# A change to a kernel

A Trainium2 kernel in raw Bass. Each change is traced through the code before it is run; then its result is given, and at the end why.

## The inputs

From the reference program:

~~~python
kernel_name = 'mk_cond_seq_d2_seqx_r2_6e005e'
~~~

The reference program's inputs, by name, type and shape:

~~~text
x: float32 [2, 2048, 512]
cond_1024: float32 [2, 512]
mask_BxSxSx11_ik0: int32 [2, 2048, 2048, 11]
L0_cond_Wq: float32 [512, 512]
L0_cond_bq: float32 [512]
L0_cond_Wk: float32 [512, 512]
L0_cond_bk: float32 [512]
L0_cond_Wv: float32 [512, 512]
L0_cond_bv: float32 [512]
L0_cond_Wo: float32 [512, 512]
L0_cond_bo: float32 [512]
L0_cond_Wln1: float32 [512, 1024]
L0_cond_bln1: float32 [1024]
L0_cond_Wln2: float32 [512, 1024]
L0_cond_bln2: float32 [1024]
L0_cond_W1: float32 [512, 2048]
L0_cond_b1: float32 [2048]
L0_cond_W2: float32 [2048, 512]
L0_cond_b2: float32 [512]
L1_cond_W_self: float32 [512, 1024]
L1_cond_b_self: float32 [512]
L1_cond_w_bias: float32 [11]
L1_cond_b_bias: float32 []
L1_cond_Wq: float32 [2, 512, 512]
L1_cond_bq: float32 [2, 512]
L1_cond_Wk: float32 [2, 512, 512]
L1_cond_bk: float32 [2, 512]
L1_cond_Wout: float32 [2, 16, 32, 512]
L1_cond_bout: float32 [2, 512]
~~~

## The kernel

This version passes the check below. Parts that the changes do not touch are left out, as marked.

~~~python
from contextlib import ExitStack
import numpy as np
import concourse.bass as bass
from concourse import mybir
F32 = mybir.dt.float32
F32R = mybir.dt.float32r
I32 = mybir.dt.int32
ALU = mybir.AluOpType
ACT = mybir.ActivationFunctionType
AX = mybir.AxisListType
B, S, D = 2, 2048, 512
H, HD = 16, 32
FF = 4 * D
NK = D // 128
# ... lines 15 to 19 left out
CH = 512
NCH = S // CH
NC8 = B * NCH
NF = FF // 128
NQ = NC8 * NF
NT = B * S // 128
NU = B * (H // 4) * NCH
# ... lines 27 to 30 left out
LINE = 512
# ... lines 32 to 63 left out
        self.bank, self.before = {}, {}
# ... lines 65 to 77 left out
        self.before[what] = self.uses[-4] if len(self.uses) > 3 else None
        self.uses.append(what)
class Front:
    def __init__(self, nc, sems, which, xin, hf, hp, parts, turned, s_parts, shared):
        self.parts, self.turned, self.s_parts = parts, turned, s_parts
        self.pe, self.act, self.dve, self.pool = nc.tensor, nc.scalar, nc.vector, nc.gpsimd
        self.which, self.xin, self.hf, self.hp = which, xin, hf, hp
        self.ps, self.ident, self.sc1, self.mhalf, self.bst, self.mv, self.ve, self.rstd, self.s_ssv, self.s_mh = shared
        self.first = NC8 * which
        (self.s_x, self.s_stats, self.s_aggr, self.s_var, self.s_rstd, self.s_norm, self.s_turn, self.s_hf, self.s_hi,
         self.s_lo) = sems
    def dve_stats(self, ci, ts):
        dve, c = self.dve, self.first + ci
# ... lines 91 to 97 left out
    def pool_rstd(self, ci):
        pool, s, c = self.pool, ci % 2, self.first + ci
# ... lines 100 to 103 left out
        pool.tensor_tensor(self.rstd[:, s, :], self.ve[:, s, :], self.mhalf[:, :], ALU.pow).then_inc(self.s_rstd, 1)
    def dve_scale(self, ci, ts):
        dve, s = self.dve, ci % 2
        dve.wait_ge(self.s_rstd, self.first + ci + 1)
        for t in ts:
            dve.tensor_scalar(self.xin[:, t, :], self.xin[:, t, :], self.mv[:, s, t, 0:1], self.rstd[:, s, t:t + 1],
                              ALU.subtract, ALU.mult).then_inc(self.s_norm, 1)
    def pe_turn(self, ci, k, bank):
        pe, c = self.pe, self.first + ci
        q = NK * c + k
        pe.wait_ge(self.s_norm, NK * (c + 1))
        if q >= NK:
            pe.wait_ge(self.s_hf, q - 1)
        for t in range(NK):
            m = pe.transpose(self.ps[:, bank, 128 * t:128 * t + 128], self.xin[:, t, 128 * k:128 * k + 128],
# ... lines 119 to 125 stand in the diff
        eng.wait_ge(self.s_turn, NK * c)
        for pb, fb in pairs:
            eng.dma_start(self.parts[32 * fb:32 * fb + 32, :, pb, :],
                          self.xin[32 * pb:32 * pb + 32, :, :].rearrange("i t (k f) -> i (t k) f", f=128)
                          [:, :, 32 * fb:32 * fb + 32]).then_inc(self.s_parts, 16)
    def dve_square(self, ci, k):
        dve = self.dve
        dve.wait_ge(self.s_parts, self.part_count(ci))
        dve.transpose(self.turned[:, k, :].rearrange("p (t s) -> p t s", t=NK),
                      self.parts[:, :, :, :].rearrange("p (t k) b f -> p t k (b f)", k=NK)[:, :, k, :]
                      ).then_inc(self.s_turn, 1)
    def act_turn(self, ci, k, bank=None):
        act, q, w, b = self.act, NK * (self.first + ci) + k, self.which, ci // NCH
        act.wait_ge(self.s_turn, q + 1)
        act.wait_ge(self.s_ssv, 3 * w + 3)
        if q >= 2:
            act.wait_ge(self.s_lo, q - 1)
        src = self.turned[:, k, :] if bank is None else self.ps[:, bank, :]
        act.activation(self.hf[:, k % 2, :], src, ACT.Identity, bias=self.sc1[:, w, 1, k, b:b + 1],
                       scale=self.sc1[:, w, 0, k, b:b + 1]).then_inc(self.s_hf, 1)
    def dve_turn(self, ci, k):
        dve, q, hp, hf = self.dve, NK * (self.first + ci) + k, self.hp[ci % 2], self.hf[:, k % 2, :]
        dve.wait_ge(self.s_hf, q + 1)
        dve.tensor_copy(hp[:, 0, k, :], hf).then_inc(self.s_hi, 1)
        dve.wait_ge(self.s_hi, q + 1)
        dve.tensor_tensor(hp[:, 1, k, :], hf, hp[:, 0, k, :].bitcast(F32), ALU.subtract).then_inc(self.s_lo, 1)
def program(nc, a):
    pe, act, dve, pool, sp = nc.tensor, nc.scalar, nc.vector, nc.gpsimd, nc.sync
    qk_d = nc.dram_tensor("qk_d", [B, 4, D, S], F32, kind="Internal").ap()
# ... lines 155 to 160 stand in the diff
    def row(name, n=D):
        return a[name].rearrange("(a n) -> a n", a=1).broadcast_to([128, n])
    def ktiles(v):
        return v.rearrange("(k p) n -> p k n", p=128)
    with ExitStack() as ctx:
        cursor = [(nc.sbuf_base + 31) // 32 * 32]
        def sem(name):
            return ctx.enter_context(nc.semaphore(name))
        def up(n, to):
            return (n + to - 1) // to * to
        def place(name, shape, at, dt=F32):
            return nc.alloc_sbuf_tensor_at(name, list(shape), dt, offset=at)
        def take(name, shape, dt=F32):
            size = 4 * int(np.prod(shape[1:]))
            at = up(cursor[0], LINE if size > LINE else 32)
            cursor[0] = at + up(size, 32)
            return place(name, shape, at, dt)
        ps = ctx.enter_context(nc.psum_tensor("ps", [128, 8, 512], F32))
        ident = take("ident", [128, 128])
# ... lines 180 to 185 left out
        base = up(cursor[0], LINE)
# ... lines 187 to 190 left out
        fsems = [sem(n) for n in ("s_x", "s_stats", "s_aggr", "s_var", "s_rstd", "s_norm", "s_turn", "s_hf", "s_hi", "s_lo")]
        shared = (ps, ident, sc1, mhalf, bst, mv, ve, rstd, s_ssv, s_mh)
        ring = Ring()
        top = nc.sbuf_top // LINE * LINE
        wln = place("wln", [128, 2, NK, 2 * D], top - 32768)
        ksb = [place("ks0", [128, 4, S], top - 32768, F32R), None]
        qsb = take("qs", [128, 3, 4, CH], F32R)
# ... lines 198 to 205 left out
        hpa1 = take("hpa1", [128, 2, NK, CH], F32R)
        hpa0 = take("hpa0", [128, 2, NK, CH], F32R)
        xina, hfa = take("xina", [128, NK, D]), take("hfa", [128, 2, CH])
        wtmp = take("wtmpa", [128, 4, D])
        wqkv = [take("w" + n, [128, 2, NK, D], F32R) for n in "qkv"]
        st = take("st", [128, 8, CH], F32R)
        vst = take("vst", [128, 4, D])
        pad = take("pad", [128, CH])
        ssT = take("ssT", [128, 2, D])
        cond4 = take("cond4", [128, NK, 32])
        s_parts = sem("s_parts")
        fa = Front(nc, fsems, 0, xina, hfa, [hpa0, hpa1], None, None, s_parts, shared)
        s_cz = sem("s_cz")
# ... lines 219 to 222 left out
        s_kd = [sem(f"s_kd{i}") for i in range(2)]
# ... lines 224 to 231 left out
        pt = take("pt", [128, 2 * ACCS + RING, 4, CH])
        hole = up(cursor[0], LINE)
        cursor[0] = hole + 2048
        accv = take("accv", [128, 2, CH])
        accs = take("accs", [128, 2, CH])
# ... lines 237 to 239 left out
        wtmpo = place("wtmpo", [128, NK, D], top - 24576)
        wo = place("wo", [128, 2, NK, D], top - 16384, F32R)
        s_vq = [sem(f"s_vq{i}") for i in range(4)]
# ... lines 243 to 251 left out
        def pe_ss_row(i, half):
            pe.wait_ge(s_cz, 2)
# ... lines 254 to 259 left out
        def act_ss_row(i):
            act.wait_ge(s_ssp, 3 * i + 1)
            act.activation(ssT[:, 0, :], ps[:, 7, :], ACT.Copy).then_inc(s_sst, 1)
# ... lines 263 to 265 left out
        def pe_ss_turn(i):
            pe.wait_ge(s_sst, 2 * i + 2)
            for n in range(2 * NK):
                c0 = 128 * (n % NK)
                m = pe.transpose(ps[:, 6 + n // NK, c0:c0 + 128], ssT[:, n // NK, c0:c0 + 128], ident[:, :])
            m.then_inc(s_ssp, 1)
        def dve_cond():
            dve.memset(cond4[:, :, :], 0.0).then_inc(s_cz, 1)
            dve.wait_ge(s_cz, 1)
            dve.wait_ge(s_sml[0], 32)
            dve.tensor_copy(cond4[:, :, 0:B], condT[:, :, :]).then_inc(s_cz, 1)
# ... lines 277 to 287 left out
        def pe_early(step):
            if step == 64:
                return
            if step == 65:
                pe.wait_ge(s_nm, 1)
                pe.transpose(ps[0:16, 6, 0:128], nm[:, :], ident[:, :]).then_inc(s_nt, 1)
# ... lines 294 to 297 left out
            if n == 0:
                pe.wait_ge(s_qd[v], 64)
                pe.wait_ge(s_kd[0], 96)
# ... lines 301 to 304 left out
            pe.matmul(ps[:, 6 + u % 2, :], qsb[:, v, hq // 4, 128 * (hq % 4):128 * (hq % 4) + 128],
                      ksb[0][:, hq // 4, CH * kc:CH * kc + CH], start=True, stop=True).then_inc(s_mm, 1)
# ... lines 307 to 335 left out
        def pe_bank_free(what):
# ... lines 337 to 340 left out
            kind, n = ring.before[what]
            if kind == "max":
                pe.wait_ge(s_mr, n + 1)
            elif kind == "row":
# ... lines 345 to 347 left out
        def pe_max(u):
# ... lines 349 to 351 left out
            if n == 0:
                pe.wait_ge(s_qd[v % 3], 64 * (v // 3 + 1))
                pe.wait_ge(s_kd[w % 2], 96 * (w // 2 + 1))
            pe_bank_free(("max", u))
            pe.matmul(ps[:, ring.bank["max", u], :], qsb[:, v % 3, hq // 4, 128 * (hq % 4):128 * (hq % 4) + 128],
                      ksb[w % 2][:, hq // 4, CH * kc:CH * kc + CH], start=True, stop=True).then_inc(s_mm, 1)
        def pe_row(v):
            pe.wait_ge(s_nm, v + 1)
            pe_bank_free(("row", v))
            pe.transpose(ps[0:16, ring.bank["row", v], 0:128], nm[:, :], ident[:, :]).then_inc(s_nt, 1)
# ... lines 362 to 368 left out
        def load_k(eng, w, r, half):
            b, f, part = w // 4, 128 * (w % 4) + 64 * half, (2, 3, 2)[r]
            eng.dma_start(ksb[w % 2][32 * r:32 * r + 32, 2 * half:2 * half + 2, :].bitcast(F32),
                         qk_d[b, part, f:f + 64, :].rearrange("(h e) s -> e h s", e=HD)).then_inc(s_kd[w % 2], 16)
        def load_q(eng, v):
            w, qc = divmod(v, NCH)
            b, f = w // 4, 128 * (w % 4)
            for r, part in enumerate((0, 0, 1)):
                eng.dma_start(qsb[32 * r:32 * r + 32, v % 3, :, :].bitcast(F32),
                             qk_d[b, part, f:f + 128, CH * qc:CH * qc + CH].rearrange("(h e) s -> e h s", e=HD)
                             ).then_inc(s_qd[v % 3], 16)
            eng.dma_start(qsb[96:98, v % 3, :, :].bitcast(F32),
                          ksb[int(v > 2)][98:100, :, 0:CH].bitcast(F32)).then_inc(s_qd[v % 3], 16)
# ... lines 382 to 448 left out
        def act_split(n, dst, src, landed, count):
            act.wait_ge(landed, count)
            act.activation(dst, src, ACT.Copy).then_inc(s_wh, 1)
# ... lines 452 to 540 left out
        def pool_qkv():
# ... lines 542 to 548 left out
            for ci in range(NC8 - 1):
                fa.pool_rstd(ci + 1)
                if ci == 1:
                    pool.wait_ge(s_ssv, 6)
                    pool.wait_ge(s_ssp, 6)
                    pool.dma_start(ksb[0][96:128, :, :].bitcast(F32).rearrange("p h (c n) -> p (h c) n", n=CH),
                                   pad[96:128, :].unsqueeze(1).to_broadcast([32, 16, CH])).then_inc(s_pad, 16)
                    pool.dma_start(qsb[96:128, :, :, :].bitcast(F32).rearrange("p s h n -> p (s h) n"),
                                   pad[96:128, :].unsqueeze(1).to_broadcast([32, 12, CH])).then_inc(s_pad, 16)
        def sp_load_x(ci):
            if ci:
                sp.wait_ge(fa.s_turn, NK * ci)
            sp.dma_start(fa.xin[:, :, :],
                         x_d[CH * ci:CH * ci + CH, :].rearrange("(t p) d -> p t d", p=128)).then_inc(fa.s_x, 16)
        def sp_load_v(w, i):
            sp.dma_start(vq[:, 4 * i:4 * i + 4, :], v_d[w][:, 4 * i:4 * i + 4, :]).then_inc(s_vq[i], 16)
        def sp_qkv():
# ... lines 566 to 570 left out
            sp.dma_start(ident[:, :], a["c_ident"]).then_inc(s_ident, 16)
# ... lines 572 to 585 left out
            for ci in range(NC8):
                b, c = divmod(ci, NCH)
                for j in range(12):
                    if ci == NC8 - 1 and j == 4:
# ... lines 590 to 592 left out
                        sp.wait_ge(fa.s_turn, NK * NC8)
# ... lines 594 to 601 left out
                    if j < 8:
                        u = 8 * ci + j
                        for x, done in ((0, s_qh), (1, s_ql)):
                            r = 2 * (u % 4) + x
                            sp.wait_ge(done, u + 1)
                            sp.dma_start(qk_d[b, 2 * (j // 4) + x, 128 * (j % 4):128 * (j % 4) + 128,
                                              CH * c:CH * c + CH], st[:, r, :].bitcast(F32)).then_inc(s_qst[r], 16)
# ... lines 609 to 624 left out
        def pe_scores(g, hh):
            v, kt = divmod(g, 16)
            w, n = v // NCH, 4 * g + hh
            if kt == 0 and hh == 0:
                pe.wait_ge(s_qd[v % 3], 64 * (v // 3 + 1))
                pe.wait_ge(s_kd[w % 2], 96 * (w // 2 + 1))
# ... lines 631 to 642 left out
        def pe_values(g):
            v, kt = divmod(g, 16)
            pe.wait_ge(s_exp, 4 * g + 4)
            if kt % 4 == 0:
                pe.wait_ge(s_vq[kt // 4], 16 * (v // NCH + 1))
# ... lines 648 to 728 left out
        def act_values(v):
# ... lines 730 to 732 left out
            act.activation(accv[:, v % 2, :], ps[:, 7, :], ACT.Copy).then_inc(s_accv, 1)
# ... lines 734 to 796 left out
        def pool_merge(v):
            whole = dma_count(v, 1, dma_tiles(v, 1)[-1]) + (16 if v < NU - 2 else 0)
            pool.wait_ge(s_dma[1], whole)
# ... lines 800 to 881 left out
        at2 = at1 + 65536
# ... lines 883 to 887 left out
        hfb = take("hfb", [128, 2, CH])
        hpb0 = take("hpb0", [128, 2, NK, CH], F32R)
        b1c = take("b1c", [128, NF])
        after_f = cursor[0]
        boB = place("boB", [128, D], hole)
        wtb = place("wtb", [128, 3, D], after_w - 16384)
# ... lines 894 to 896 left out
        aT = place("aT", [128, 4, 2, D], base + 16384, F32R)
        ao5 = place("ao5", [128, 5, D], base + 32768)
        assert cursor[0] <= top - 16384
        cursor[0] = after_f
        hpb1 = take("hpb1", [128, 2, NK, CH], F32R)
        partsb = place("partsb", [128, NK * NK, 4, 32], top - 10240)
        fb = Front(nc, fsems, 1, xinb, hfb, [hpb0, hpb1], partsb, xinb, s_parts, shared)
        s_a3 = [sem(f"s_a3{i}") for i in range(3)]
        s_a8 = s_a3 + s_vq + [s_kd[0]]
# ... lines 906 to 909 left out
        def ff_part(n):
            c0, k = divmod(n, 8)
            if k < 4:
                return w1[:, c0, 0, k, :], w1[:, c0, 1, k, :]
            return w2[:, c0, 0, k - 4, :], w2[:, c0, 1, k - 4, :]
# ... lines 915 to 928 left out
        def sp_ff_weights(n):
            c0, k = divmod(n, 8)
            if k < 4:
                src = ktiles(a["W1"])[:, k, 512 * c0:512 * c0 + 512]
            else:
                src = ktiles(a["W2"])[:, 4 * c0 + k - 4, :]
# ... lines 935 to 955 left out
        def sp_load_x2(ci):
            sp.dma_start(fb.xin[:, :, :],
                         x2_d[CH * ci:CH * ci + CH, :].rearrange("(t p) d -> p t d", p=128)).then_inc(fb.s_x, 16)
        def sp_out():
# ... lines 960 to 962 left out
            for t in range(NT):
                if t + 2 < NT:
                    sp_load_residual(t + 2)
                if t and t + 7 < NT:
# ... lines 967 to 981 left out
        def pe_out_tile(t):
# ... lines 983 to 985 left out
            if 16 <= t < 20:
# ... lines 987 to 989 left out
                fb.pe_turn(0, t - 16, (3, 7)[t % 2])
# ... lines 991 to 1000 left out
        def pe_out():
            for t in range(1, NT):
                pe_out_tile(t)
        def act_out_turn(t):
# ... lines 1005 to 1009 left out
            act.activation(aT[:, t % 4, 0, :], ao_slot(t), ACT.Copy).then_inc(s_oh, 1)
        def act_out():
            act_out_turn(2)
            for t in range(NT):
                if t + 3 < NT:
# ... lines 1015 to 1017 left out
                if 16 <= t < 20:
                    fb.act_turn(0, t - 16, (3, 7)[t % 2])
# ... lines 1020 to 1023 left out
        def dve_out():
            dve_out_turn(2)
            for t in range(NT):
                if t + 3 < NT:
# ... lines 1028 to 1037 left out
                if t in (8, 9):
                    fb.dve_stats(0, (2 * t - 16, 2 * t - 15))
                if t in (10, 11):
                    fb.dve_scale(0, (2 * t - 20, 2 * t - 19))
                if 16 <= t < 20:
                    fb.dve_turn(0, t - 16)
        def pool_out():
            pool.wait_ge(s_bias, 64)
            for t in range(NT):
                if t == 6:
                    pool_values(NU - 1)
                if t == 10:
                    fb.pool_rstd(0)
                pool.wait_ge(s_x3[t % 5], 16 * (t // 5 + 1))
                pool.tensor_tensor(x2[:, t % 5, :], x2[:, t % 5, :], boB[:, :], ALU.add).then_inc(s_ob, 1)
        def out_over(eng):
            eng.wait_ge(s_om, NT)
            eng.wait_ge(s_oo, NT)
            eng.wait_ge(s_wlo, 24)
            eng.wait_ge(s_bias, 80)
            eng.wait_ge(fb.s_lo, NK * (fb.first + 1))
            for j in range(5):
                eng.wait_ge(s_x2[j], 16 * ((NT - 1 - j) // 5 + 1))
        b2B = take("b2B", [128, D])
        g32 = take("g32", [128, 3, CH])
        gp = take("gp", [128, 2, 2, CH], F32R)
        res = take("res", [128, 4, D])
        after_res = up(cursor[0], LINE)
        wtf = take("wtf", [128, 4, D])
        s_f1, s_g, s_gh, s_gl, s_f2, s_rb, s_ro = (sem(n) for n in (
# ... lines 1068 to 1073 stand in the diff
        wkT = [home(f"wkT{d}", at1 + 16384 * (d + 1)) for d in range(2)]
        wqT = [home(f"wqT{d}", at1 + 16384 * (d + 1) + 8192) for d in range(2)]
        woT0 = home("woT0", at2)
        wn = place("wn", [128, NK, 520], at2 + 8192)
        ww = [home(f"ww{d}", at1 + 49152 + 8192 * d) for d in range(2)]
        woT = [woT0, wcT]
        x40 = place("x40", [NB, D], nc.sbuf_top - 2048)
        spot, spots = [0], ((at2 + 65536, 28672), (after_res, 9056))
        def early(name, *shape, dt=F32):
            n = (4 * int(np.prod(shape[1:])) + 31) // 32 * 32
            if spot[0] < spots[0][1] < spot[0] + n:
                spot[0] = spots[0][1]
            at = spot[0]
            spot[0] += n
            at = spots[0][0] + at if at < spots[0][1] else spots[1][0] + at - spots[0][1]
            return place(name, shape, at, dt)[(slice(None),) * len(shape)]
# ... lines 1090 to 1104 left out
        (s_xT, s_xTc, s_nz, s_nzm, s_nzb, s_prep, s_qt, s_qtc, s_kvm, s_kv, s_rowm, s_rhi,
         s_rlo, s_khm, s_kh, s_wwm, s_wwa, s_wwd, s_ggm, s_ggh, s_ggl, s_vwm, s_vw, s_wvh, s_wvl) = (
            sem(n) for n in ("s_xT", "s_xTc", "s_nz", "s_nzm", "s_nzb", "s_prep",
                             "s_qt", "s_qtc", "s_kvm", "s_kv", "s_rowm", "s_rhi", "s_rlo", "s_khm", "s_kh", "s_wwm",
                             "s_wwa", "s_wwd", "s_ggm", "s_ggh", "s_ggl", "s_vwm", "s_vw", "s_wvh", "s_wvl"))
        NSMALL = 14
        LAST = NC8 - 1
        def pe_ff1(q):
            ci, f = divmod(q, NF)
            hp, r = fb.hp[ci % 2], q % 2
            if f == 0:
                pe.wait_ge(fb.s_lo, NK * (fb.first + ci + 1))
# ... lines 1117 to 1125 left out
        def pe_ff2(q):
# ... lines 1127 to 1130 left out
            for t in range(4):
                if f == 0 and ci:
                    pe.wait_ge(s_ro, 4 * (ci - 1) + t + 1)
# ... lines 1134 to 1145 left out
        def pe_graph_start(f):
            if f == 1:
                pe.wait_ge(fb.s_lo, NK * (fb.first + NC8))
                pe.wait_ge(s_x40, 32)
                for k in range(NK):
                    m = pe.transpose(ps[:, 6, NB * k:NB * k + NB], x40[0:NB, 128 * k:128 * k + 128], ident[0:NB, 0:NB])
                m.then_inc(s_xT, 1)
            elif f == 2:
                pe.wait_ge(s_nz, 2)
                pe.matmul(ps[:, 7, 0:NB], nz40[:, 1:2].to_broadcast([NB, 128]), ident[0:NB, 0:NB],
# ... lines 1156 to 1185 left out
        def pe_ff():
            pe.wait_ge(s_accs, NU)
            pe_ff1(0)
            for q in range(NQ):
                if q == 0:
                    pe.wait_ge(s_oo, NT)
# ... lines 1192 to 1197 left out
        def act_rows(i, bank, w):
# ... lines 1199 to 1201 left out
            act.activation(rt[:, 0, 0:w].bitcast(F32R), ps[0:4, bank, 0:w], ACT.Copy).then_inc(s_rhi, 1)
        def act_graph_start(f):
            if f == 1:
                act.wait_ge(s_xT, 1)
                act.activation(xT40.rearrange("p k n -> p (k n)"), ps[:, 6, 0:NK * NB], ACT.Copy).then_inc(s_xTc, 1)
            elif f in (7, 8):
                act_rows(f - 7, 14 - f, D)
        def act_ff():
            act.wait_ge(s_ol, NT)
            act.wait_ge(s_bias, 80)
            for q in range(NQ + 1):
# ... lines 1213 to 1219 left out
                if q:
                    ci, f = divmod(q - 1, NF)
                    if 9 <= f < 13 and ci + 1 < NC8:
                        fb.act_turn(ci + 1, f - 9)
# ... lines 1224 to 1241 left out
        def dve_rows(i, b, bank, c0, w):
# ... lines 1243 to 1249 left out
            dve.scalar_tensor_tensor(out=rows[0:4, b, c0:c0 + w], in0=hi, scalar=sel[:, 0:1], in1=lo, op0=ALU.mult,
# ... lines 1251 to 1263 left out
        def dve_graph_start(f):
# ... lines 1265 to 1274 left out
                dve.tensor_copy(qtT, ps[:, 7, 0:8].rearrange("p (n b) -> p n b", b=2)).then_inc(s_qtc, 1)
                dve.wait_ge(s_nzb, 1)
                dve.wait_ge(s_qtc, 1)
                dve.tensor_tensor(
                    kvt.rearrange("p k (b n) -> p k b n", b=B),
                    nzb.rearrange("p (b n) -> p b n", b=B).unsqueeze(1).to_broadcast([128, NK, B, NG]),
                    qtT.unsqueeze(3).to_broadcast([128, NK, B, NG]), ALU.mult).then_inc(s_kv, 1)
                dve.wait_ge(s_kv, 1)
                dve.wait_ge(s_small, 16 * NSMALL)
                dve.tensor_tensor(kvt, kvt, colb[:, 0, :].unsqueeze(2).to_broadcast([128, NK, NB]),
                                  ALU.add).then_inc(s_kv, 1)
                dve.wait_ge(s_kv, 2)
                dve.wait_ge(s_kvm, 1)
                dve.tensor_tensor(kvT, kvt, ps[:, 6, 0:NK * NB].rearrange("p (k n) -> p k n", n=NB),
                                  ALU.add).then_inc(s_kv, 1)
# ... lines 1290 to 1295 stand in the diff
            dve_gelu(0)
            for q in range(NQ):
                ci, f = divmod(q, NF)
                if ci + 1 < NC8:
                    if f == 3:
                        fb.dve_stats(ci + 1, range(NK))
# ... lines 1302 to 1307 stand in the diff
                    if f == 9 and ci:
                        dve.wait_ge(s_f1, NF * ci)
                    fb.dve_turn(ci + 1, f - 9)
                if q < 12:
                    dve_ff_weights(8 + 2 * q)
                    dve_ff_weights(9 + 2 * q)
                if f == NF - 1:
                    for t in range(4):
                        dve.wait_ge(s_f2, 4 * q + t + 1)
                        dve.wait_ge(s_rb, 4 * ci + t + 1)
                        dve.tensor_tensor(res[:, t, :], ps[:, t, :], res[:, t, :], ALU.add).then_inc(s_ro, 1)
                if ci == LAST:
                    dve_graph_start(f)
        def pool_graph_start(f):
            if f == 1:
# ... lines 1323 to 1332 left out
            elif f == 6:
                kvT4 = kvT.rearrange("p k (b n) -> p k b n", b=B)
                pool.wait_ge(s_kv, 3)
                pool.wait_ge(s_prep, 3)
                for b in range(B):
                    for d in range(2):
                        pool.tensor_copy(kvr[:, d, b, :, :, d, :], kvT4[:, :, b, :].unsqueeze(2)
                                         .to_broadcast([128, NK, 4, NG])).then_inc(s_prep, 1)
                pool.wait_ge(s_f2, 4 * (NF * LAST + 8))
                wl = wn[:, :, D:D + 8].rearrange("p k (b n) -> p k b n", b=B)
                pool.tensor_copy(wl[:, :, :, 0:2], qtT.unsqueeze(3).to_broadcast([128, NK, B, 2])).then_inc(s_prep, 1)
                for b in range(B):
                    pool.tensor_copy(wl[:, :, b, 2:4], colb[:, 0, :].unsqueeze(2)
                                     .to_broadcast([128, NK, 2])).then_inc(s_prep, 1)
        def pool_ff():
# ... lines 1348 to 1358 stand in the diff
                pool_graph_start(f)
        def sp_graph_weights(f):
            if f in (3, 7, 11):
                sp.wait_ge(s_f1, NF * LAST + f + 2)
            if f == 3:
                sp.dma_start(wcT, ktiles(a["WsT"][D:2 * D, :])).then_inc(s_cw_wc, 16)
                sp.dma_start(wvT, ktiles(a["WsT"][0:D, :])).then_inc(s_cw_wv, 16)
            elif f == 7:
                sp.dma_start(wkT[0], ktiles(a["gWkT"][0])).then_inc(s_cw_k0, 16)
                sp.dma_start(wqT[0], ktiles(a["gWqT"][0])).then_inc(s_cw_q0, 16)
            elif f == 11:
                sp.dma_start(wkT[1], ktiles(a["gWkT"][1])).then_inc(s_cw_k1, 16)
                sp.dma_start(wqT[1], ktiles(a["gWqT"][1])).then_inc(s_cw_q1, 16)
            elif f == 4:
                sp.wait_ge(s_f2, 4 * (NF * LAST + f + 1))
                sp.dma_start(wn[:, :, 0:D], ktiles(a["Ws"][:, 0:D])).then_inc(s_cw_nat, 16)
                sp.dma_start(woT0, ktiles(a["gWoT"][0])).then_inc(s_cw_o0, 16)
        def sp_graph_start(f):
            if f == 0:
                sp.wait_ge(fb.s_lo, NK * (fb.first + NC8))
# ... lines 1379 to 1389 left out
                    sp.dma_start(dst, src).then_inc(s_small, 16)
            elif f == 9:
                sp.wait_ge(s_rowm, 2)
                sp.dma_start(wcT, ktiles(a["gWoT"][1])).then_inc(s_cw_o1, 16)
        def sp_ff():
            out_over(sp)
            for n in range(8, 12):
                sp_ff_weights(n)
            sp.dma_start(b2B[:, :], row("b2")).then_inc(s_bias, 16)
            for q in range(NQ):
                ci, f = divmod(q, NF)
                if q < 10:
                    sp_ff_weights(12 + 2 * q)
                    sp_ff_weights(13 + 2 * q)
                if f == 1:
# ... lines 1405 to 1415 stand in the diff
                        sp.wait_ge(s_ro, 4 * ci + t + 1)
                        sp.dma_start(x3_d[rows0:rows0 + 128, :], res[:, t, :]).then_inc(s_rs[t], 16)
                if ci == LAST:
                    sp_graph_weights(f)
                    sp_graph_start(f)
        def ff_over(eng):
            eng.wait_ge(s_f1, NQ)
            eng.wait_ge(s_f2, 4 * NQ)
            eng.wait_ge(s_ro, 4 * NC8)
        held = after_w + 28672
        wvp = place("wvp", [128, 2, NK, D], held, F32R)
        vw = place("vw", [128, B, WG, 128], held + 16384)
        after_vw = held + 16384 + 4 * B * WG * 128
        gg = place("gg", [128, B, 2, NK, 640], at2 + 24576, F32R)
        WB = ((5, 6), (7, 0), (1, 2), (3, 4))
        def pe_ww(d, g):
# ... lines 1432 to 1437 left out
            elif n == 1:
                pe.wait_ge(s_kh, 2)
                pe.wait_ge(s_ro, 4 * NC8)
# ... lines 1441 to 1451 left out
        def pe_gg(d, kv_):
# ... lines 1453 to 1456 left out
            if n >= 4:
                pe.wait_ge(s_ggl, 2 * (n - 4) + 2)
# ... lines 1459 to 1465 left out
        def pe_vw(b):
            pe.wait_ge(s_ggl, 14)
# ... lines 1468 to 1480 left out
        def pe_rows(n):
            d, b = divmod(n, B)
            bank = (5, 6, 3, 4)[n]
            pe.wait_ge(s_ggl, 16)
            for g in range(NK):
                m = pe.matmul(ps[0:4, bank, 80 * g:80 * g + 80], lqw[:, d, g, b, :], khb[:, d, b, g, :],
                              start=True, stop=True)
            m.then_inc(s_rowm, 1)
        def pe_graph_shared():
            pe.wait_ge(s_g, NQ)
            pe_kh(1, 4)
            for d in range(2):
                for g in range(NK):
                    pe_ww(d, g)
            for d in range(2):
                for kv_ in range(NK):
                    pe_gg(d, kv_)
# ... lines 1498 to 1504 stand in the diff
            act.wait_ge(s_f1, NQ)
            for n in range(8):
                d, g = divmod(n, NK)
                act.wait_ge(s_wwm, 2 * n + 1)
                act.activation(ww[d][:, g, 0:260], ps[:, WB[n % 4][0], 0:260], ACT.Copy).then_inc(s_wwa, 1)
                if n == 3:
                    ff_over(act)
                    act.wait_ge(s_cw_wv, n_cw)
                    act.activation(wvp[:, 0, :, :], wvT, ACT.Copy).then_inc(s_wvh, 1)
            for n in range(8):
                d, kv_ = divmod(n, NK)
                for half in range(2):
                    c0 = 320 * d + 160 * half
                    act.wait_ge(s_ggm, 2 * n + half + 1)
                    act.activation(gg[:, :, 0, kv_, c0:c0 + 160],
                                   ps[:, WB[n % 4][half], 0:320].rearrange("p (b c) -> p b c", b=B),
                                   ACT.Copy).then_inc(s_ggh, 1)
# ... lines 1522 to 1528 left out
        def dve_graph_shared():
# ... lines 1530 to 1542 left out
            for n in range(8):
                d, kv_ = divmod(n, NK)
                for half in range(2):
                    c0 = 320 * d + 160 * half
                    dve.wait_ge(s_ggh, 2 * n + half + 1)
                    dve.tensor_tensor(gg[:, :, 1, kv_, c0:c0 + 160],
                                      ps[:, WB[n % 4][half], 0:320].rearrange("p (b c) -> p b c", b=B),
                                      gg[:, :, 0, kv_, c0:c0 + 160].bitcast(F32), ALU.subtract).then_inc(s_ggl, 1)
# ... lines 1551 to 1553 left out
            dve_zero(0)
            dve_edges(0)
            dve_turn_x(0)
            for b in range(B):
                dve.wait_ge(s_vwm, b + 1)
                for bank, q0, nq in ((1 + b, 0, 4), (5 + b, 4, 1)):
                    dve.tensor_tensor(vw[:, b, q0:q0 + nq, :].rearrange("p q (h e) -> p (q h) e", e=32),
                                      ps[:, bank, 0:128 * nq].rearrange("p (h e) -> p h e", e=32),
                                      bm[:, 4 * q0:4 * (q0 + nq)].unsqueeze(2).to_broadcast([128, 4 * nq, 32]),
                                      ALU.mult).then_inc(s_vw, 1)
        NX = 5
        at3 = at1 + 16384
        def whole(name, *shape, at, dt=F32):
            return place(name, [128, *shape], at, dt)[(slice(None),) * (1 + len(shape))]
        xt, ot, xp = (whole("xt", NX, D, at=at3), whole("ot", 3, D, at=at3 + 10240),
                      whole("xp", 2, 2, D, at=at3 + 16384, dt=F32R))
# ... lines 1570 to 1575 stand in the diff
        ms = take("ms", [128, 40])
        vb = take("vb", [128, 40])
        c2 = take("c2", [128, 2, 40])
        mx = take("mx", [128, 2, 32])
        sm = take("sm", [128, 2, 32])
        rc = take("rc", [128, 2, 32])
        tsum = take("tsum", [128, 2])
        nzt = take("nzt", [128, 2, 4])
        nzT = take("nzT", [128, 2, 128], F32R)
        s_xt, n_xt = s_x3, [(NT - 1 - i) // 5 + 1 for i in range(5)]
        s_ad, n_ad = s_a3, [(NT - 1 - i) // 8 + 1 for i in range(3)]
        s_st, n_st = s_x2, [(NT - 1 - i) // 5 + 1 for i in range(5)]
        (s_nz1, s_zs, s_nzv, s_tx, s_xh, s_xl, s_tz, s_zT, s_edge, s_score, s_self, s_af, s_mx, s_sub, s_ex, s_sm,
         s_rc, s_w, s_tw, s_wT, s_hd, s_out) = (
            sem(n) for n in ("s_nz1", "s_zs", "s_nzv", "s_tx", "s_xh", "s_xl", "s_tz", "s_zT", "s_edge", "s_score",
                             "s_self", "s_af", "s_mx", "s_sub", "s_ex", "s_sm", "s_rc", "s_w", "s_tw", "s_wT", "s_hd",
                             "s_out"))
        def weights_read(eng):
            eng.wait_ge(s_wwm, 16)
            for t in range(4):
                eng.wait_ge(s_rs[t], 16 * (n_rs + NC8))
        def sp_graph_load(t):
            i, j = t % NX, t % 3
# ... lines 1599 to 1610 stand in the diff
                if t + 4 < NT:
                    sp_graph_load(t + 4)
                if t >= 0:
                    sp.wait_ge(s_out, t + 1)
# ... lines 1615 to 1629 stand in the diff
                pe.wait_ge(s_zT, t)
            pe.transpose(ps[0:4, 7, 0:128], nzt[:, t % 2, :], ident[:, :]).then_inc(s_tz, 1)
        def pe_score(t):
            b, j = t // (NT // B), t % 2
            pe.wait_ge(s_xl, t + 1)
            if t:
                pe.wait_ge(s_af, 2 * t)
            else:
                pe.wait_ge(s_vw, 4)
            for i, (x, y) in enumerate(TRI):
                for k in range(NK):
                    for d in range(2):
                        pe.matmul(ps[:, 1 + d, 0:320], xp[:, j, x, 128 * k:128 * k + 128],
                                  gg[:, b, y, k, 320 * d:320 * d + 320], start=(i == 0 and k == 0), stop=False)
            pe.wait_ge(s_zT, t + 1)
# ... lines 1645 to 1649 left out
        def pe_self(t):
            b, j = t // (NT // B), t % 2
# ... lines 1652 to 1655 left out
            for i, (x, y) in enumerate(TRI):
                for k in range(NK):
                    pe.matmul(ps[:, 3 + j, :], xp[:, j, x, 128 * k:128 * k + 128], wvp[:, y, k, :],
# ... lines 1659 to 1661 left out
        def pe_turn_w(t):
            pe.wait_ge(s_w, t + 1)
            for i in range(2):
                if t:
                    pe.wait_ge(s_wT, 2 * (t - 1) + i + 1)
                for q in range(3 - i):
                    c0 = 128 * (3 * i + q)
                    m = pe.transpose(ps[:, 5 + i, 128 * q:128 * q + 128], ex[:, t % 2, c0:c0 + 128], ident[:, :])
                m.then_inc(s_tw, 1)
        def pe_heads(t):
            b, j = t // (NT // B), t % 2
            for q in range(WG):
                if q % 3 == 0:
                    pe.wait_ge(s_wT, 2 * t + q // 3 + 1)
                m = pe.matmul(ps[:, 3 + j, 96 * q:96 * q + 128], wT[:, j, q, :], vw[:, b, q, :],
# ... lines 1677 to 1691 stand in the diff
                    pe_turn_nz(t + 2)
                if t >= 0:
                    pe_heads(t)
        def act_zero(t):
            j = t % 2
            act.wait_ge(s_xt[t % NX], 16 * (n_xt[t % NX] + t // NX + 1))
            if t:
                act.wait_ge(s_zs, t)
            if t >= 2:
# ... lines 1701 to 1710 stand in the diff
                act.wait_ge(s_self, t - 1)
            act.activation(nzT[0:4, t % 2, :], ps[0:4, 7, 0:128], ACT.Copy).then_inc(s_zT, 1)
        def act_turn_w(t):
            for i in range(2):
                nq = 3 - i
                act.wait_ge(s_tw, 2 * t + i + 1)
                if t >= 2:
                    act.wait_ge(s_hd, t - 1)
                act.activation(wT[:, t % 2, 3 * i:3 * i + nq, :],
                               ps[:, 5 + i, 0:128 * nq].rearrange("p (q n) -> p q n", n=128), ACT.Copy).then_inc(s_wT, 1)
        def act_graph():
            act_zero(1)
            act_turn_x(1)
            act_turn_nz(1)
            for t in range(-1, NT):
                if t >= 0:
                    act_turn_w(t)
                if 0 <= t and t + 2 < NT:
                    act_zero(t + 2)
                    act_turn_x(t + 2)
                if t + 1 < NT:
                    act.wait_ge(s_sub, t + 2)
                    if t >= 1:
                        act.wait_ge(s_tw, 2 * t)
                    act.activation(ex[:, (t + 1) % 2, :], af[:, (t + 1) % 2, :], ACT.Exp).then_inc(s_ex, 1)
                if 0 <= t and t + 2 < NT:
                    act_turn_nz(t + 2)
        def dve_zero(t):
            j = t % 2
            dve.wait_ge(s_zs, t + 1)
            dve.wait_ge(s_nz1, 2)
            if t >= 2:
# ... lines 1743 to 1751 stand in the diff
            awv = aw.rearrange("p (m l) -> p m l", l=L)
            dve.wait_ge(s_ad[t % 3], 16 * (n_ad[t % 3] + t // 3 + 1))
            if t:
                dve.wait_ge(s_edge, 5 * t)
            dve.tensor_reduce(deg[:, :], av, AX.X, ALU.add).then_inc(s_edge, 1)
            dve.tensor_tensor(awv, av, wbB[:, 0:11].unsqueeze(1).to_broadcast([128, 40, L]), ALU.mult).then_inc(s_edge, 1)
            dve.wait_ge(s_edge, 5 * t + 1)
            dve.tensor_scalar(ms[:, :], deg[:, :], 0.0, -NEG, ALU.is_le, ALU.mult).then_inc(s_edge, 1)
            dve.wait_ge(s_edge, 5 * t + 2)
            dve.tensor_reduce(vb[:, :], awv, AX.X, ALU.add).then_inc(s_edge, 1)
            dve.wait_ge(s_edge, 5 * t + 4)
            if t >= 2:
                dve.wait_ge(s_af, 2 * (t - 1))
            dve.scalar_tensor_tensor(out=c2[:, t % 2, :], in0=vb[:, :], scalar=wbB[:, 11:12], in1=ms[:, :],
                                     op0=ALU.add, op1=ALU.add).then_inc(s_edge, 1)
# ... lines 1767 to 1784 left out
            j = t % 2
            dve.wait_ge(s_ex, t + 1)
            dve.tensor_reduce(sm[:, j, :], groups(ex[:, j, :]), AX.X, ALU.add).then_inc(s_sm, 1)
            dve.wait_ge(s_sm, t + 1)
            if t >= 2:
                dve.wait_ge(s_w, t - 1)
            dve.reciprocal(rc[:, j, :], sm[:, j, :]).then_inc(s_rc, 1)
        def dve_graph_out(t):
            dve.wait_ge(s_hd, t + 1)
            if t >= 3:
                dve.wait_ge(s_st[t % 3], 16 * (n_st[t % 3] + t // 3))
            dve.scalar_tensor_tensor(out=ot[:, t % 3, :], in0=ps[:, 3 + t % 2, :], scalar=0.0, in1=xt[:, t % NX, :],
                                     op0=ALU.max, op1=ALU.add).then_inc(s_out, 1)
        def dve_graph():
            dve_zero(1)
# ... lines 1800 to 1805 stand in the diff
                    dve_zero(t + 2)
                    dve_turn_x(t + 2)
                    dve_edges(t + 2)
                if t + 1 < NT:
                    dve_soft2(t + 1)
                if t >= 0:
# ... lines 1812 to 1817 stand in the diff
            pool.wait_ge(s_wvl, 1)
            for t in range(NT):
                j = t % 2
                a3, e3 = groups(af[:, j, :]), groups(ex[:, j, :])
                pool.wait_ge(s_mx, t + 1)
                pool.tensor_tensor(a3, a3, mx[:, j, :].unsqueeze(2).to_broadcast([128, 32, NG]),
                                   ALU.subtract).then_inc(s_sub, 1)
                pool.wait_ge(s_rc, t + 1)
                pool.tensor_tensor(e3, e3, rc[:, j, :].unsqueeze(2).to_broadcast([128, 32, NG]),
                                   ALU.mult).then_inc(s_w, 1)
        pe_qkv()
        pe_attention()
        pe_out()
        pe_ff()
        pe_graph_shared()
# ... lines 1833 to 1886 left out
def kernel(**inputs):
# ... lines 1888 to 1891 left out
    aps = {n: nc.dram_tensor("in_" + n, v.shape, mybir.dt.from_np(v.dtype), kind="ExternalInput").ap()
           for n, v in arrays.items()}
    aps["out"] = nc.dram_tensor("out_0", (B, S, D), F32, kind="ExternalOutput").ap()
# ... lines 1895 to 1897 left out
~~~

## The check

Each version is built for the chip and then run in the instruction-level simulator with its race detector on. The run must end, and the outputs must be finite and agree with the reference within bounds. A version can fail by a data race, a semaphore race, a deadlock, NaN or inf, wrong values, a read of memory that it has not written, or a refusal by the build. The simulator fills memory that was never written with NaN and refuses most reads of bytes that still belong to an earlier tile.

## Change 1, to the kernel above

~~~diff
--- before.py
+++ after.py
@@ -119,7 +119,7 @@
                              self.ident[:, :])
         m.then_inc(self.s_turn, 1)
     def part_count(self, ci):
-        return 256 * ci
+        return 256 * (2 * ci - 1)
     def load_parts(self, eng, ci, pairs):
         c = self.first + ci
         eng.wait_ge(self.s_norm, NK * (c + 1))
@@ -155,6 +155,7 @@
     v_d = nc.dram_tensor("v_d", [4 * B, 128, S // 128, 128], F32, kind="Internal").ap()
     ao_d = nc.dram_tensor("ao_d", [NT, 128, D], F32, kind="Internal").ap()
     x2_d = nc.dram_tensor("x2_d", [B * S, D], F32, kind="Internal").ap()
+    x3T_d = nc.dram_tensor("x3T_d", [NC8 - 1, 128, NK, CH], F32, kind="Internal").ap()
     x3_d = nc.dram_tensor("x3_d", [B * S, D], F32, kind="Internal").ap()
     x_d = a["x"].rearrange("b s d -> (b s) d")
     out_d = a["out"].rearrange("b s d -> (b s) d")
@@ -1068,6 +1069,32 @@
             "s_f1", "s_g", "s_gh", "s_gl", "s_f2", "s_rb", "s_ro"))
         s_rd, n_rd = s_qd, [4 * ((NU + 2 - i) // 3) for i in range(3)] + [0]
         s_rs, n_rs = s_vst, NC8
+        x3t = place("x3t", [128, 2, CH], after_res)
+        s_x3s, s_x3t = s_cz, s_vq[3]
+        def x3_parts_count(ci):
+            return 256 * (2 * ci + 2 if ci < NC8 - 1 else 2 * NC8 - 1)
+        def pool_x3_parts(ci):
+            pool.wait_ge(s_ro, 4 * ci + 4)
+            pool.wait_ge(fb.s_turn, NK * (fb.first + min(ci + 2, NC8)))
+            if ci == NC8 - 1:
+                pool.wait_ge(s_x3s, 2 + NK * ci)
+            for pb in range(4):
+                for fb_ in range(4):
+                    pool.dma_start(partsb[32 * fb_:32 * fb_ + 32, :, pb, :],
+                                   res[32 * pb:32 * pb + 32, :, :].rearrange("i t (k f) -> i (t k) f", f=128)
+                                   [:, :, 32 * fb_:32 * fb_ + 32]).then_inc(s_parts, 16)
+        def dve_x3_square(ci, k):
+            n = NK * ci + k
+            dve.wait_ge(s_parts, x3_parts_count(ci))
+            if n >= 2:
+                dve.wait_ge(s_x3t, 192 + 16 * (n - 1))
+            dve.transpose(x3t[:, n % 2, :].rearrange("p (t s) -> p t s", t=NK),
+                          partsb[:, :, :, :].rearrange("p (t k) b f -> p t k (b f)", k=NK)[:, :, k, :]
+                          ).then_inc(s_x3s, 1)
+        def sp_x3_store(ci, k):
+            n = NK * ci + k
+            sp.wait_ge(s_x3s, 2 + n + 1)
+            sp.dma_start(x3T_d[ci, :, k, :], x3t[:, n % 2, :]).then_inc(s_x3t, 16)
         def home(name, at):
             return place(name, [128, NK, 512], at)[:, :, :]
         wcT, wvT = home("wcT", at1), home("wvT", at1 + 8192)
@@ -1290,6 +1317,7 @@
             elif f in (7, 8):
                 dve_rows(f - 7, f - 7, 14 - f, 0, D)
             elif f == 9:
+                dve.wait_ge(s_x3t, 192 + 64 * (NC8 - 1))
                 dve_kh(0, 7)
         def dve_ff():
             out_over(dve)
@@ -1302,6 +1330,9 @@
                         fb.dve_scale(ci + 1, range(NK))
                     if 9 <= f < 13:
                         fb.dve_square(ci + 1, f - 9)
+                if ci and f in (4, 5):
+                    for k in (2 * f - 8, 2 * f - 7):
+                        dve_x3_square(ci - 1, k)
                 if q + 1 < NQ:
                     dve_gelu(q + 1)
                 if ci + 1 < NC8 and 9 <= f < 13:
@@ -1348,11 +1379,15 @@
             out_over(pool)
             pool.wait_ge(s_bias, 96)
             for ci in range(NC8):
+                if ci:
+                    pool_x3_parts(ci - 1)
                 for t in range(4):
                     pool.wait_ge(s_rd[t], 16 * (n_rd[t] + ci + 1))
                     pool.tensor_tensor(res[:, t, :], res[:, t, :], b2B[:, :], ALU.add).then_inc(s_rb, 1)
                 if ci + 1 < NC8:
                     fb.pool_rstd(ci + 1)
+                    if ci:
+                        pool.wait_ge(s_x3s, 2 + NK * ci)
                     fb.load_parts(pool, ci + 1, [(pb, fb) for pb in range(4) for fb in range(4)])
             pool.wait_ge(fb.s_lo, NK * (fb.first + NC8))
             for f in (1, 2, 6):
@@ -1405,11 +1440,16 @@
                     if ci + 1 < NC8:
                         sp.wait_ge(fb.s_hf, NK * (fb.first + ci + 1))
                         sp_load_x2(ci + 1)
+                    if ci:
+                        sp.wait_ge(s_parts, x3_parts_count(ci - 1))
                     for t in range(4):
                         rows0 = CH * ci + 128 * t
                         if ci:
                             sp.wait_ge(s_rs[t], 16 * (n_rs + ci))
                         sp.dma_start(res[:, t, :], x2_d[rows0:rows0 + 128, :]).then_inc(s_rd[t], 16)
+                if ci and f in (4, 5):
+                    for k in (2 * f - 8, 2 * f - 7):
+                        sp_x3_store(ci - 1, k)
                 if f == NF - 1:
                     for t in range(4):
                         rows0 = CH * ci + 128 * t
@@ -1498,7 +1538,6 @@
             for n in range(4):
                 pe_rows(n)
             pe_vw(0)
-            pe_turn_x(0)
             pe_turn_nz(0)
             pe_vw(1)
         def act_graph_shared():
@@ -1570,6 +1609,8 @@
         af, aw = whole("af", 2, 640, at=at3 + 24576), whole("aw", 40 * L, at=at3 + 29696)
         ex, junk = whole("ex", 2, 640, at=at1 + 8192), whole("junk", D, at=at1 + 13312)
         wT = whole("wT", 2, WG, 128, at=at1)
+        xtt = whole("xtt", 3, D, at=up(at2 + 16512, LINE))
+        FROM = NT - 4
         cursor[0] = after_vw
         ad = take("ad", [128, 3, 40 * L], I32)
         deg = take("cnt", [128, 40])
@@ -1599,12 +1640,19 @@
             if t >= NX:
                 sp.wait_ge(s_out, t - NX + 1)
             sp.dma_start(xt[:, i, :], x3_d[128 * t:128 * t + 128, :]).then_inc(s_xt[i], 16)
+            if t < FROM:
+                if t >= 3:
+                    sp.wait_ge(s_xl, t - 2)
+                ci, c0 = t // 4, 128 * (t % 4)
+                sp.dma_start(xtt[:, j, :].rearrange("p (k n) -> p k n", k=NK),
+                             x3T_d[ci, :, :, c0:c0 + 128]).then_inc(s_vq[j], 16)
             if t >= 3:
                 sp.wait_ge(s_edge, 5 * (t - 3) + 2)
             sp.dma_start(ad[:, j, :], a["adj"][128 * t:128 * t + 128, :]).then_inc(s_ad[j], 16)
         def sp_graph():
             ff_over(sp)
             weights_read(sp)
+            sp.wait_ge(s_x3t, 192 + 64 * (NC8 - 1))
             for t in range(3):
                 sp_graph_load(t)
             for t in range(-1, NT):
@@ -1615,15 +1663,6 @@
                     sp.dma_start(out_d[128 * t:128 * t + 128, :], ot[:, t % 3, :]).then_inc(s_st[t % 3], 16)
             for i in range(3):
                 sp.wait_ge(s_st[i], 16 * (n_st[i] + (NT - 1 - i) // 3 + 1))
-        def pe_turn_x(t):
-            pe.wait_ge(s_xt[t % NX], 16 * (n_xt[t % NX] + t // NX + 1))
-            if t:
-                pe.wait_ge(s_xl, t)
-            else:
-                pe.wait_ge(s_ggl, 16)
-            for k in range(NK):
-                m = pe.transpose(ps[:, 0, 128 * k:128 * k + 128], xt[:, t % NX, 128 * k:128 * k + 128], ident[:, :])
-            m.then_inc(s_tx, 1)
         def pe_turn_nz(t):
             pe.wait_ge(s_nzv, t + 1)
             if t:
@@ -1677,15 +1716,12 @@
                               start=False, stop=(q == WG - 1), skip_group_check=True)
             m.then_inc(s_hd, 1)
         def pe_graph():
-            pe_turn_x(1)
             pe_turn_nz(1)
             for t in range(-1, NT):
                 if t + 1 < NT:
                     pe_score(t + 1)
                 if t >= 0:
                     pe_turn_w(t)
-                if 0 <= t and t + 2 < NT:
-                    pe_turn_x(t + 2)
                 if t + 1 < NT:
                     pe_self(t + 1)
                 if 0 <= t and t + 2 < NT:
@@ -1701,10 +1737,13 @@
                 act.wait_ge(s_nzv, t - 1)
             act.activation(junk, xt[:, t % NX, :], ACT.Copy, accum_out=tsum[:, j:j + 1]).then_inc(s_zs, 1)
         def act_turn_x(t):
-            act.wait_ge(s_tx, t + 1)
+            if t < FROM:
+                act.wait_ge(s_vq[t % 3], 192 + 16 * (t // 3 + 1))
+            else:
+                act.wait_ge(s_tx, t - FROM + 1)
             if t >= 2:
                 act.wait_ge(s_self, t - 1)
-            act.activation(xp[:, t % 2, 0, :], ps[:, 0, :], ACT.Copy).then_inc(s_xh, 1)
+            act.activation(xp[:, t % 2, 0, :], xtt[:, t % 3, :], ACT.Copy).then_inc(s_xh, 1)
         def act_turn_nz(t):
             act.wait_ge(s_tz, t + 1)
             if t >= 2:
@@ -1743,9 +1782,13 @@
                 dve.wait_ge(s_tz, t - 1)
             dve.tensor_scalar(nzt[:, j, 0:2], tsum[:, j:j + 1].to_broadcast([128, 2]), 0.0, None,
                               ALU.not_equal).then_inc(s_nzv, 1)
+        def dve_square_x(t):
+            n = NK * (t - FROM)
+            dve.wait_ge(s_parts, x3_parts_count(NC8 - 1))
+            dve.transpose(xtt[:, t % 3, :], partsb[:, n:n + NK, :, :].rearrange("p k b f -> p (k b f)")).then_inc(s_tx, 1)
         def dve_turn_x(t):
             dve.wait_ge(s_xh, t + 1)
-            dve.tensor_tensor(xp[:, t % 2, 1, :], ps[:, 0, :], xp[:, t % 2, 0, :].bitcast(F32),
+            dve.tensor_tensor(xp[:, t % 2, 1, :], xtt[:, t % 3, :], xp[:, t % 2, 0, :].bitcast(F32),
                               ALU.subtract).then_inc(s_xl, 1)
         def dve_edges(t):
             av = ad[:, t % 3, :].rearrange("p (m l) -> p m l", l=L)
@@ -1800,6 +1843,8 @@
             dve_edges(1)
             dve_turn_x(1)
             for t in range(-1, NT):
+                if FROM <= t + 2 < NT:
+                    dve_square_x(t + 2)
                 if t + 1 < NT:
                     dve_soft1(t + 1)
                 if 0 <= t and t + 2 < NT:
@@ -1812,6 +1857,7 @@
                     dve_graph_out(t)
         def pool_graph():
             ff_over(pool)
+            pool_x3_parts(NC8 - 1)
             weights_read(pool)
             pool.memset(nzT[:, :, :].rearrange("p t n -> p (t n)").bitcast(F32), 0.0).then_inc(s_nz1, 1)
             pool.memset(nzt[:, :, :], 1.0).then_inc(s_nz1, 1)
~~~

### Trace

1. Hunks in order.
 - `part_count` becomes `256 * (2 * ci - 1)`, a threshold on `s_parts`.
 - New DRAM `x3T_d` [7,128,4,512].
 - New `x3t` [128,2,512] at `after_res`. The aliases are `s_x3s` = `s_cz` and `s_x3t` = `s_vq[3]`. New helpers are `x3_parts_count`, `pool_x3_parts`, `dve_x3_square`, `sp_x3_store`.
 - DVE waits on `s_x3t` before `dve_kh(0,7)`.
 - DVE squares at f 4 and 5. Pool adds parts before its bias adds and a wait before `load_parts`. SP waits on `s_parts` before reloading `res` and stores at f 4 and 5.
 - `pe_turn_x` and its calls go, freeing bank 0.
 - New `xtt` [128,3,512] at `up(at2 + 16512)`, with `FROM` = 28. SP loads it on `s_vq[0..2]`.
 - `act_turn_x` and `dve_turn_x` read `xtt` instead of PSUM.
 - `dve_square_x` serves t = 28..31. `pool_graph` calls `pool_x3_parts(7)`.

2. `s_parts` counts. Each batch is 16 DMAs of 16, so 256. Pool order is load(1), x3(0), load(2), x3(1), and so on. Load(1) ends at 256 and load(2) at 768, matching 256*(2ci-1). x3(0) ends at 512 = 256*2, x3(6) at 14*256, x3(7) at 15*256 = 256*(2*8-1). Can a later batch fill an earlier wait? x3(0) starts after `fb.s_turn` reaches 4*(8+2) = 40, which means `dve_square(1)` has finished and its wait at 256 was passed. Load(2) starts after `pool.wait_ge(self.s_x3s, ...)` in effect, `s_x3s >= 2+4*1`, so the four x3 squares of chunk 0 are done. Only full batch totals are waited for, and batches do not overlap. These waits are sound.

3. `partsb` reuse. x3(ci) overwrites only after squares through chunk ci+1, by `NK * (fb.first + min(ci + 2, NC8))`; the last value is 64 = 4*16, reachable. x3(7) additionally waits `s_x3s >= 30`, the squares of 0..6. Closed for both directions of overwrite.

4. Does SP overwrite `res` while Pool's DMAs read it? Chunk ci reload waits `s_parts >= x3_parts_count(ci-1)`, the full total, and `s_rs[t]`. Closed. In the graph phase, the takes from `after_vw` start 21504 bytes above `held` and add about 8 KiB, while `res` lies about 32.8 KB above `held` if `held` follows `hpb0`. The lines placing `xinb` are left out, so this layout is inferred, but nothing printed lands on `res`.

5. Could the new waits cycle? Iteration ci=1: Pool x3(0) needs `s_ro >= 4` (DVE, end of ci=0) and turn 40 (DVE f 9..12 of ci=0). SP at f==1 waits 512, then loads. DVE f==4 needs 512. Pool then adds, runs rstd after DVE f==3, and waits 6 on `s_x3s`, given by DVE at f 5. DVE's square n=2 needs SP's store 0, which SP issues at f==4 after square 0. No cycle.

6. Base of `s_vq[3]`. Eight w loads give 128, and `s_a8` holds eight semaphores over 32 tiles, 4 each, so 64. The sum is 192, as written. `s_cz` was 2 after `dve_cond`, matching the +2.

7. `x3t` slots. Square n writes slot n%2. For n >= 2:
 `dve.wait_ge(s_x3t, 192 + 16 * (n - 1))`
 The intent is that store n-2 has finished reading. SP does:
 `sp.wait_ge(s_x3s, 2 + n + 1)`
 `sp.dma_start(x3T_d[ci, :, k, :], x3t[:, n % 2, :]).then_inc(s_x3t, 16)`
 Trips: square 0 gives `s_x3s` 3 and SP issues store 0. Square 1 has no `s_x3t` wait, gives 4, and SP issues store 1. SP does not wait between the two stores. Square 2 now waits for 208.
 Question: does 208 prove store 0 complete? Both stores are in flight and both increment `s_x3t`. The Trainium skill's DMA page states that a DMA's increment of 16 is the sum of separate engine completions, that DMAs from one issuing engine are not completed in FIFO order, and that with two in flight on one semaphore a threshold can pass before the earlier has landed. So 8 increments of store 0 plus 8 of store 1 meet 208, or all 16 of store 1 alone. Does another line hold store 1 back? Square 1 waits only `s_parts`; the SP store waits only `s_x3s`. None does.

8. A middle trip: n=4 (chunk 1, k=0) waits 240, needing stores 0..2, while store 3 was issued without waiting for store 2. No wait separates the two stores. n=27 waits 192+416 = 608 with stores 25 and 26 possibly open. The condition therefore repeats on every chunk from ci=1 to ci=7. The consequence would be DVE overwriting slot 0 while store 0 still reads it, although the wait being satisfiable by different increments comes first.

9. Comparison with neighbours: `s_qst[r]`, `s_rs[t]`, `s_st[t % 3]` and `s_qd[v % 3]` are one semaphore per slot. `s_x3t` is one for two slots, so that protection is missing here.

10. `xtt`. Bytes: `wn` ends at at2+8192+8320 = at2+16512; `xtt` takes 6144, to about at2+23040 if aligned, below `gg` at at2+24576. SP writes after `ff_over`. Each slot has its own `s_vq[j]`, reloading after `s_xl >= t-2`; one load per semaphore is open. The squares at t = 28..31 overwrite the slot that `dve_turn_x(t-3)` read; DVE's wait on `s_score` in `dve_soft1(t-3)` covers that read, since `pe_score(t-3)` waits `s_xl >= t-2`, with `s_xh` covering ACT. Threshold `s_tx` t-27 counts from 1. Closed.

11. Layout values. Parts hold row 32fb+i, column f' = x[32pb+i, 128k+32fb+f']; 32x32 block transposes give feature rows and token columns, so `xtt[f, 128k+token]` equals the removed PE transpose. Correct. All operands of the DVE transpose are SBUF.

12. Removed waits. `pe_turn_x(0)` waited `s_ggl >= 16`, which `pe_rows` also waits. `xp` lies over `wkT[1]`; ACT has waited on `s_ggm` through 16, after PE's `pe_kh(1, 4)`. Closed.

13. `x3t` overlaps `wtf`, last used at q = 11, and `early` tiles in the second spot. The f==9 wait of 640 guards one writer; the `early` list is left out, so which other tiles fall there is undecidable. SP's x3T loads wait 640, the full total of 28 stores, so that wait is sound.

14. Weighing: counts, layout and deadlock checks close. What stays open is `s_x3t`: intermediate thresholds on a semaphore that two unordered stores increment, present on the first chunk with stores. The forecast is a semaphore race report at the DVE wait for 208, with a data race on `x3t` as its shadow.

Verdict before the run: it fails with a semaphore race (chance of passing: 20 in 100).

### Result

The version failed with a semaphore race.

~~~text
SemaphoreRace: DVE (I-31980) waits for semaphore $163 s_vq3 >= 208, which can be met by SP (I-37507) (incremented it to 208) and also by SP (I-37509) (incremented it to 224): on hardware the wait may pass after either.
~~~

## Trying a fix

Step 7 found it: DVE's `s_vq3 >= 208` is square 2's wait, and stores 0 (to 208) and 1 (to 224) are both open. `sp_x3_store` must order each store after its predecessor's completion, which also mends the later pairs.

~~~diff
--- before.py
+++ after.py
@@ -1095,4 +1095,5 @@
             n = NK * ci + k
             sp.wait_ge(s_x3s, 2 + n + 1)
+            sp.wait_ge(s_x3t, 192 + 16 * n)
             sp.dma_start(x3T_d[ci, :, k, :], x3t[:, n % 2, :]).then_inc(s_x3t, 16)
         def home(name, at):
~~~

Store n now starts only when stores 0 to n-1 have landed, so DVE's threshold for n-2 counts increments that all precede store n-1's. SP waits only on work already issued, so no cycle arises, and the total stays 640. The open risk is a hidden second fault: `x3t` shares bytes with `wtf` and perhaps with `early` tiles whose lines are left out. A pass is the likelier result. Chance of passing: 77 in 100.

The patched version passed the check.

The run confirms that ordering SP's stores removes the reported race; the patched version was not run on a chip. It cures the fault, since an increment that DVE's wait does not count now follows those counted. It adds more order than slot reuse needs: no two `x3t` stores overlap, and SP's later work queues behind the wait. The forecast's `early` overlap rested on left-out lines.

## Why change 1 failed

The deciding rule is from the Trainium skill's DMA page: a DMA's 16 is the sum of separate engine completions, and two DMAs in flight on one semaphore can fill each other's count. Before the change there was no `x3t` and no such store; PE transposed `xt` into PSUM bank 0.

A chip is exposed too: by the page, DVE could overwrite slot 0 while store 0 still reads it, putting wrong data in `x3T_d`. Not run.

The trace in hindsight. The forecast was right, and step 7 decided it. Its "SP does not wait between the two stores" is too wide: SP waits there on `s_x3s` for square 1, as the end of that step says, and only a wait on `s_x3t` is missing. Step 2 quotes `self.s_x3s`, but the printed line is `pool.wait_ge(s_x3s, 2 + NK * ci)`; its threshold of 6 is as the step has it. Step 8's 240 and 608 recount correctly; the message names only the first trip, so it does not test them. Step 4's place for `res` and step 13's `early` tiles rested on left-out lines, as the trace says; step 12's reads of `wkT[1]` by `pe_kh(1, 4)` also lie in left-out lines, which it does not say. The patched version keeps the counts, layout and placements of steps 2 to 6 and 10 to 13, step 13's waits for 640 included, and the simulator raised nothing against them. It settles nothing about the chip.

To carry over. When a change adds a double-buffered DMA store, check whether two stores can be in flight on one semaphore while a wait asks for less than the full total of those issued. Such a wait does not show that the older slot is free; one semaphore per slot does, and so does holding each store until the one before it has completed, at the price of their overlap.
